# A change to a kernel

A Trainium2 kernel in raw Bass. Each change is traced through the code before it is run; then its result is given, and at the end why.

## The inputs

From the reference program:

~~~python
kernel_name = 'mk_seq_postln_d1_jaxref_r8_a4a2a6'
~~~

The reference program's inputs, by name, type and shape:

~~~text
L0_attn_x: float32 [8, 256, 128]
L0_attn_q_w: float32 [16, 64, 128]
L0_attn_q_b: float32 [16, 1, 64]
L0_attn_k_w: float32 [16, 64, 128]
L0_attn_k_b: float32 [16, 1, 64]
L0_attn_v_w: float32 [16, 64, 128]
L0_attn_v_b: float32 [16, 1, 64]
L0_attn_l_w: float32 [128, 1024]
L0_attn_l_b: float32 [1, 128]
L0_ffn_Wqkv: float32 [6, 128, 3072]
L0_ffn_q_scale: float32 [6, 64]
L0_ffn_k_scale: float32 [6, 64]
L0_ffn_Wo: float32 [6, 1024, 128]
L0_ffn_ln_g: float32 [6, 128]
L0_ffn_ln_b: float32 [6, 128]
L0_ffn_W1: float32 [6, 128, 682]
L0_ffn_b1: float32 [6, 682]
L0_ffn_W2: float32 [6, 341, 128]
L0_ffn_b2: float32 [6, 128]
~~~

## The kernel

This version passes the check below. Parts that the changes do not touch are left out, as marked.

~~~python
from contextlib import ExitStack
import numpy as np
import concourse.bass as bass
from concourse import mybir
F32 = mybir.dt.float32
BF16 = mybir.dt.bfloat16
I32 = mybir.dt.int32
ALU = mybir.AluOpType
ACT = mybir.ActivationFunctionType
AX = mybir.AxisListType
PARTS = 128
BATCHES, TOKENS, DIM = 8, 256, 128
HEADS, HEAD = 16, 64
INNER = HEADS * HEAD
PAIRS = HEADS // 2
LAYERS = 6
WINDOW = 32
TILES = TOKENS // PARTS
GROUPS = 4
PER_GROUP = HEADS // GROUPS
FF = int(DIM * 4 * 2 / 3)
FF_CHUNKS = [(0, 128), (128, 128), (256, FF - 256)]
UNITS = LAYERS * BATCHES
RING = 2 * BATCHES
EPS = 1e-5
RSQRT_BITS = 0x5F3759DF
QK_SCALE = 8.0
MASKED = -1e30
# ... lines 29 to 52 left out
    def __init__(self, n, par, count):
        self.n, self.par, self.count = n, par, count
        self.static = isinstance(n, int)
        self.live = not self.static or 0 <= n < count
    def back(self):
        return Unit(self.n - 1, 1 - self.par, self.count)
def lag(unit, s, k):
    return (unit, s - k) if s >= k else (unit.back(), s - k + 8)
def need(eng, sem, value):
    if not isinstance(value, int) or value > 0:
        eng.wait_ge(sem, value)
def over_units(eng, iteration, count, first, last):
    def at(i, par):
        iteration(Unit(i + 1, 1 - par, count), Unit(i, par, count), Unit(i - 1, 1 - par, count))
    for i in range(-1, first):
        at(i, i % 2)
    with eng.Fori(first, last, 2) as r:
        at(r, first % 2)
        at(r + 1, 1 - first % 2)
    for i in range(last, count + 2):
        at(i, i % 2)
def postln_kernel(nc, x, q_w, q_b, k_w, k_b, v_w, v_b, l_w, l_b, Wqkv, q_scale, k_scale, Wo,
# ... lines 75 to 77 left out
    with ctx:
        def sb(name, shape, dt=F32):
            return ctx.enter_context(nc.sbuf_tensor(name, shape, dt))
        def sem(name):
            return ctx.enter_context(nc.semaphore(name))
        psA = [ctx.enter_context(nc.psum_tensor(f"psA{i}", [PARTS, 512], F32)) for i in range(2)]
        psS = [ctx.enter_context(nc.psum_tensor(f"psS{i}", [PARTS, 512], F32)) for i in range(2)]
        psT = [ctx.enter_context(nc.psum_tensor(f"psT{i}", [PARTS, 512], F32)) for i in range(2)]
        psX = ctx.enter_context(nc.psum_tensor("psX", [PARTS, 512], F32))
        psC = ctx.enter_context(nc.psum_tensor("psC", [PARTS, 512], F32))
# ... lines 88 to 99 left out
        QB, KB, LB = 0, PAIRS, 2 * PAIRS
        LNG = LB + 1
# ... lines 102 to 107 left out
        X = sb("X", [PARTS, RING * TOKENS])
        x1 = sb("x1", [PARTS, BATCHES * TOKENS])
        arena = sb("arena", [PARTS, 8192])
        taken = [0]
        def part(columns, view=None, **sizes):
            ap = arena[:, taken[0]:taken[0] + columns]
            taken[0] += columns
            return ap.rearrange(view, **sizes) if view else ap
        wT = part(4 * INNER, "p (m n) -> p m n", m=4)
        xraw = part(BATCHES * TOKENS, "p (t d) -> p t d", d=DIM)
        raw_l = part(INNER, "p (c n) -> p c n", n=PARTS)
        vb = part(INNER)
# ... lines 120 to 123 left out
        PT = [part(512) for _ in range(2)]
        gate, hid = (part(3 * TOKENS, "p (c t) -> p c t", c=3) for _ in range(2))
        Sc = part(HEADS * WINDOW, "p (h k) -> p h k", k=WINDOW)[0:WINDOW]
        xn, xg = part(TOKENS), part(TOKENS)
        xs1 = [sb(f"xs1_{i}", [PARTS, TOKENS]) for i in range(2)]
        xs = [sb(f"xs{i}", [PARTS, TOKENS]) for i in range(2)]
        qT = [sb(f"qT{i}", [PARTS, PAIRS, TOKENS]) for i in range(2)]
        kT = [sb(f"kT{i}", [PARTS, PAIRS, TOKENS]) for i in range(2)]
        V = sb("V", [PARTS, 2, TILES, HEADS, HEAD])
        Vc_all = sb("Vc", [PARTS, 2 * HEADS * HEAD])
        Vc = Vc_all[0:WINDOW, :].rearrange("p (a h e) -> p a h e", a=2, e=HEAD)
        scales = Vc_all[:, 0:LAYERS * 4 * HEAD].rearrange("p (l j d) -> p l j d", l=LAYERS, j=4)
        cT = [sb(f"cT{i}", [PARTS, PAIRS, TOKENS]) for i in range(2)]
        n2 = [sb(f"n2{i}", [PARTS, 16]) for i in range(2)]
        rn = [sb(f"rn{i}", [PARTS, 16]) for i in range(2)]
        E = [sb(f"E{i}", [PARTS, 512]) for i in range(4)]
        mx = [sb(f"mx{i}", [PARTS, PER_GROUP]) for i in range(2)]
        nm = [sb(f"nm{i}", [PARTS, PER_GROUP]) for i in range(4)]
        sums = [sb(f"sums{i}", [PARTS, PER_GROUP]) for i in range(4)]
        corner_sums = sb("corner_sums", [WINDOW, PER_GROUP])
        rinv = [sb(f"rinv{i}", [PARTS, 4]) for i in range(4)]
        Vs = [sb(f"Vs{i}", [PARTS, 2, HEAD]) for i in range(4)]
        mc = sb("mc", [WINDOW, HEADS])
        Ec = [sb(f"Ec{i}", [WINDOW, 128]) for i in range(2)]
        PcT = [sb(f"PcT{i}", [WINDOW, 128]) for i in range(2)]
        xr = [sb(f"xr{i}", [PARTS, TOKENS]) for i in range(2)]
        xsh = [sb(f"xsh{i}", [PARTS, TOKENS]) for i in range(2)]
        csq = sb("csq", [PARTS, TOKENS])
        rstd = sb("rstd", [PARTS, TOKENS])
        var = sb("var", [PARTS, 16])
        rdev = sb("rdev", [PARTS, 16])
        guess = [sb(f"guess{i}", [PARTS, 16]) for i in range(2)]
        def quarters(t):
            return [t[:, 2 * k:2 * k + 2, :].rearrange("p c t -> p (c t)") for k in range(4)]
        y, y_squares, y_dev, yn, yo = (quarters(t) for t in (qT[0], kT[1], cT[0], qT[1], kT[0]))
        centred_y, spread_y = psS + psT, psA + [psX, psC]
        x_in = sem("x_in")
        raw_in = [sem(f"raw_in{i}") for i in range(4)]
        ident_in = sem("ident_in")
        const_in = sem("const_in")
        bias_in = sem("bias_in")
        param_in = sem("param_in")
        scale_in = sem("scale_in")
        wqkv_in = sem("wqkv_in")
# ... lines 168 to 172 left out
        sp_passed = sem("sp_passed")
        pool_passed = sem("pool_passed")
        act_passed = sem("act_passed")
        halves_ready = sem("halves_ready")
# ... lines 177 to 207 left out
        guarded = sem("guarded")
# ... lines 209 to 232 left out
        wo_done = sem("wo_done")
        resid = sem("resid")
        xsh_ready = sem("xsh_ready")
# ... lines 236 to 238 left out
        eps_added = sem("eps_added")
        rdev_done = sem("rdev_done")
        spread = sem("spread")
# ... lines 242 to 256 left out
        y_rdev = sem("y_rdev")
# ... lines 258 to 262 left out
        def bank1(s, j):
            return (psS, psT)[s % 2][j]
        def use_s(s):
            return s + 2 * (s > 3)
        CORNER_USE = 4
        def chunk_of(g, k):
            return 4 * (g // 2) + g % 2 + 2 * k
        def head_of(g, j):
            return 2 * PER_GROUP * (g // 2) + 2 * j + g % 2
        def table(layer, tile, which):
            return bass.ds(((layer * TILES + tile) * 4 + which) * HEAD, HEAD)
        def layer_of(n):
            if isinstance(n, int):
                return n // BATCHES
            return nc.s_assert_within(n >> 3, 0, LAYERS - 1, skip_runtime_bounds_check_because="a unit's number is under UNITS")
        def slot(u, first=0, count=TOKENS):
            return bass.ds((u & (RING - 1)) * TOKENS + first, count)
        def heads8(ap):
            return ap.rearrange("p (h d) -> p h d", d=HEAD)
        block = ctx.enter_context(nc.Block())
        @block.sync
        def _(sp):
# ... lines 285 to 291 left out
            for at, src in ((QB, q_b.rearrange("(c a) o p -> c (a o p)", a=2)), (KB, k_b.rearrange("(c a) o p -> c (a o p)", a=2)),
                            (LB, l_b), (LNG, ln_g), (LNB, ln_b), (B2, b2)):
                sp.dma_start(rows[at:at + src.shape[0], :], src).then_inc(param_in, 16)
            for c, (off, m) in enumerate(FF_CHUNKS):
                for k in range(2):
                    at = B1 + (3 * k + c) * LAYERS
                    sp.dma_start(rows[at:at + LAYERS, 0:m], b1[:, k * FF + off:k * FF + off + m]).then_inc(param_in, 16)
            sp.dma_start(vb[:, :], v_b.rearrange("h o p -> (o h p)").partition_broadcast(PARTS)).then_inc(bias_in, 16)
            for dst, src in ((mean, mean_d), (centre, centre_d), (band, band_d), (corner, corner_d), (rotary, rotary_d)):
# ... lines 301 to 308 left out
            def load_wqkv(layer):
                sp.dma_start(wqkv[:, bass.ds((layer & 1) * (3 * INNER), 3 * INNER)], Wqkv[bass.ds(layer, 1)].rearrange("o d n -> d (o n)")).then_inc(wqkv_in, 16)
            def load_wo(layer):
                heads = Wo[bass.ds(layer, 1)].rearrange("o (g a r p) d -> a p (o g) r d", g=GROUPS, a=2, r=2)
                for k in range(2):
                    for r in range(2):
                        sp.dma_start(wo[64 * k:64 * k + 64, r:PAIRS:2, :], heads[k][:, :, r, :]).then_inc(wo_in, 16)
            def load_w1(layer):
                sp.dma_start(w1[:, :], W1[bass.ds(layer, 1)].rearrange("o d n -> d (o n)")).then_inc(w1_in, 16)
            def load_w2(layer):
                sp.dma_start(w2[:, 0:2, :], W2[bass.ds(layer, 1), 0:256, :].rearrange("o (c p) d -> p (o c) d", p=PARTS)).then_inc(w2_in, 16)
                sp.dma_start(w2[0:FF - 256, 2, :], W2[bass.ds(layer, 1), 256:FF, :].rearrange("o p d -> p (o d)")).then_inc(w2_in, 16)
# ... lines 321 to 324 left out
            def corner_values(u):
                sp.wait_ge(v_stored, 4 * u + 2)
                sp.sem_inc(sp_passed, 1)
                need(sp, pv_done, 8 * u - 3)
                sp.sem_inc(sp_passed, 1)
                sp.dma_start(Vc[:, bass.ds(u & 1, 1)], V[PARTS - WINDOW:PARTS, bass.ds(u & 1, 1), 0]).then_inc(vc_in, 16)
# ... lines 331 to 336 left out
            def next_layer(layer, units, two_ahead):
                sp.wait_ge(wo_done, layer * BATCHES)
                sp.sem_inc(sp_passed, 1)
                load_wo(layer)
# ... lines 341 to 363 left out
        def _(pool):
            nc.gpsimd.memset(rows[:, :], 0.0).then_inc(cleared, 1)
            pool.wait_ge(const_in, 16 * 5)
            pool.wait_ge(scale_in, 16 * 6)
            rot = rotary[:, :].rearrange("p (t n) -> p t n", t=TILES)
            tab = tables[:, :].rearrange("p (l t n) -> p l t n", l=LAYERS, t=TILES)
            for layer in range(LAYERS):
                for tile in range(TILES):
                    nc.gpsimd.tensor_tensor(tab[:, layer, tile, :], rot[:, tile, :],
                                            scales[:, layer].rearrange("p a d -> p (a d)"), ALU.mult).then_inc(tables_ready, 1)
            def rsqrt(dst, src, t):
                pool.sem_inc(pool_passed, 1)
                nc.gpsimd.tensor_scalar(dst.bitcast(I32), src.bitcast(I32), -0.5, float(RSQRT_BITS), ALU.mult, ALU.add)
                for _ in range(3):
                    pool.drain()
                    nc.gpsimd.tensor_tensor(t, dst, dst, ALU.mult)
                    pool.drain()
                    nc.gpsimd.tensor_tensor(t, t, src, ALU.mult)
                    pool.drain()
                    nc.gpsimd.tensor_scalar(t, t, -0.5, 1.5, ALU.mult, ALU.add)
                    pool.drain()
                    last = nc.gpsimd.tensor_tensor(dst, dst, t, ALU.mult)
                return last
            def first_attention(a, b, c):
                if c.live:
                    pool.wait_ge(eps1, c.n + 1)
                    rsqrt(rdev[:, 0:2], var[:, 0:2], guess[0][:, 0:2]).then_inc(rdev1, 1)
            over_units(pool, first_attention, BATCHES, 2, BATCHES - 2)
            def iteration(a, b, c):
                for s in range(8):
                    if c.live and s == 5:
                        pool.wait_ge(eps_added, c.n + 1)
                        need(pool, spread, c.n)
                        rsqrt(rdev[:, 0:2], var[:, 0:2], guess[0][:, 0:2]).then_inc(rdev_done, 1)
                    if a.live:
                        pool.wait_ge(sin_done, 8 * a.n + s + 1)
                        nc.gpsimd.tensor_tensor(qs[s % 4][:, :], qs[s % 4][:, :], qc[s % 2][:, :], ALU.add).then_inc(added, 1)
                    if a.live and s % 2:
                        k = (s // 2) % 2
                        pool.wait_ge(guarded, 4 * a.n + s // 2 + 1)
                        rsqrt(rn[k][:, :], n2[k][:, :], guess[1][:, :])
                        pool.drain()
                        for j in range(2):
                            t = qs[(s - 1 + j) % 4]
                            nc.gpsimd.tensor_tensor(heads8(t[:, :]), heads8(t[:, :]), rn[k][:, 8 * j:8 * j + 8].unsqueeze(2).to_broadcast([PARTS, 8, HEAD]),
                                                    ALU.mult).then_inc(rotated, 1)
            pool.wait_ge(tables_ready, LAYERS * TILES)
            over_units(pool, iteration, UNITS, FIRST, LAST)
            pool.wait_ge(y_eps, 1)
            rsqrt(rdev[:, :], var[:, :], guess[0][:, :]).then_inc(y_rdev, 1)
        @block.tensor
        def _(pe):
            pe.wait_ge(ident_in, 16)
            for n in range(12):
                if n < 4:
                    pe.wait_ge(x_in, 16)
                elif n % 2 == 0:
                    pe.wait_ge(raw_in[(n - 4) // 2], 16)
                need(pe, turned_out, n - 1)
                for j in range(4):
                    src = xraw[:, 4 * n + j, :] if n < 4 else raw[(n - 4) // 2][:, 4 * (n % 2) + j, :]
                    mm = nc.tensor.transpose(psT[n % 2][:, 128 * j:128 * j + 128], src, ident[:, :])
                mm.then_inc(turned, 1)
            pe.wait_ge(param_in, 16 * 12)
            pe.wait_ge(turned_out, 11)
            nc.tensor.transpose(psT[0][:, 0:128], rows[:, :], ident[:, :]).then_inc(turned, 1)
            pe.wait_ge(turned_out, 13)
            def variances(bank, at, tiles, squares=csq):
                for t in range(tiles):
                    mm = nc.tensor.matmul(bank[:, at + t:at + t + 1], squares[:, 128 * t:128 * t + 128], mean[:, 0:1], start=True, stop=True)
                return mm
            def spread_out(bank, at, tiles, first=0):
                for t in range(tiles):
                    mm = nc.tensor.matmul(bank[:, at + 128 * t:at + 128 * t + 128], rdev[:, first + t:first + t + 1].to_broadcast([PARTS, PARTS]), ident[:, :], start=True, stop=True)
                return mm
            def first_attention(a, b, c):
                for s in range(8):
                    if b.live:
                        for j in range(2):
                            need(pe, exp1, 4 * (8 * b.n + s - 2) + 2 * j + 2)
                            if j == 0:
                                pe.wait_ge(qk1_stored, 8 * b.n + s + 1)
                            for t in range(2):
                                mm = nc.tensor.matmul(bank1(s, j)[:, 256 * t:256 * t + 256], kT[b.par][64 * j:64 * j + 64, s, 128 * t:128 * t + 128],
# ... lines 448 to 475 left out
                    if c.live and s == 2:
                        pe.wait_ge(resid1, c.n + 1)
                        nc.tensor.matmul(psC[:, 0:256], centre[:, :], xr[c.par][:, :], start=True, stop=True).then_inc(centred1, 1)
                    if c.live and s == 3:
                        pe.wait_ge(csq1, c.n + 1)
                        variances(psC, 256, 2).then_inc(var1, 1)
                    if c.live and s == 5:
                        pe.wait_ge(rdev1, c.n + 1)
                        spread_out(psC, 256, 2).then_inc(spread1, 1)
            pe.wait_ge(const_in, 16 * 5)
            over_units(pe, first_attention, BATCHES, 2, BATCHES - 2)
            def free_scores(b, k):
                u, k = (b.n, k - 2) if k >= 2 else (b.n - 1, k + 8)
                if CORNER_USE <= k < CORNER_USE + 2:
                    need(pe, corner_stored, 2 * u + k - CORNER_USE + 1)
                else:
                    need(pe, exped, 8 * u + (k if k < CORNER_USE else k - 2) + 1)
            def free_turn(kinds):
                for s_, unit, slot in kinds:
                    if unit.live:
                        need(pe, s_, 8 * unit.n + slot + 1)
            def iteration(a, b, c):
                for s in range(8):
# ... lines 499 to 503 left out
                    def turn_weights():
                        pe.wait_ge(weighted, 8 * bp2.n + sb2 + 1)
                        free_turn([(a_stored, ap1, sa1)] + ([(p_stored, bp4, sb4)] if b.static else []))
                        for j in range(PER_GROUP):
                            mm = nc.tensor.transpose(psT[s % 2][:, 128 * j:128 * j + 128], E[sb2 % 4][:, 128 * j:128 * j + 128], ident[:, :])
                        mm.then_inc(p_turned, 1)
# ... lines 510 to 521 left out
                    if b.live:
# ... lines 523 to 525 left out
                        if s < 4:
                            pe.wait_ge(a_stored, 8 * b.n + (2 if g < 2 else 4))
                        nc.tensor.matmul(psS[k][:, :], ident_h[:, :], band_h[:, :, :].rearrange("p h k -> p (h k)"), start=True, stop=False, skip_group_check=True)
                        for j in range(PER_GROUP):
# ... lines 530 to 545 left out
                    if c.live and s == 5:
                        pe.wait_ge(csq_done, c.n + 1)
                        variances(psC, 256, 2).then_inc(var_done, 1)
                    if a.live and s % 2:
                        w = s // 2
# ... lines 551 to 583 left out
            def feed_forward(a, c, c1, s):
                if c1.live and s == 0:
                    off, m = FF_CHUNKS[2]
                    need(pe, v_stored, 4 * a.n if not a.static else 4 * min(a.n, UNITS))
                    nc.tensor.matmul(psA[1][0:m, 0:256], w1[:, FF + off:FF + off + m], xg[:, :], start=True, stop=True)
                    nc.tensor.matmul(psA[1][0:m, 256:512], w1[:, off:off + m], xg[:, :], start=True, stop=True).then_inc(gates_done, 1)
                if c1.live and s == 1:
                    pe.wait_ge(gate_stored, 2 * c1.n + 1)
                    for k in range(2):
                        mm = nc.tensor.matmul(psC[:, 256 * k:256 * k + 256], w1[:, 128 * k:128 * k + 128], xg[:, :], start=True, stop=True)
                    mm.then_inc(a_done, 1)
                if c1.live and s == 2:
# ... lines 596 to 607 left out
                    pe.wait_ge(wo_in, (layer_of(c.n) + 1) * 64)
                    need(pe, hid_done, 2 * c.n)
                if s == 2 or s == 3:
                    for h in range(4 * (s - 2), 4 * (s - 2) + 4):
                        mm = nc.tensor.matmul(psC[:, 0:256], wo[:, h, :], cT[c.par][:, h, :], start=h == 0, stop=h == PAIRS - 1)
                if s == 3:
                    mm.then_inc(wo_done, 1)
                if s == 4:
                    pe.wait_ge(xsh_ready, c.n + 1)
                    nc.tensor.matmul(psC[:, 0:256], centre[:, :], xsh[c.par][:, :], start=True, stop=True).then_inc(centred, 1)
                if s == 6:
                    pe.wait_ge(rdev_done, c.n + 1)
                    spread_out(psC, 256, 2).then_inc(spread, 1)
                if s == 7:
                    pe.wait_ge(xg_done, c.n + 1)
                    pe.wait_ge(w1_in, (layer_of(c.n) + 1) * 16)
                    for k in range(2):
                        mm = nc.tensor.matmul(psC[:, 256 * k:256 * k + 256], w1[:, FF + 128 * k:FF + 128 * k + 128], xg[:, :], start=True, stop=True)
                    mm.then_inc(gates_done, 1)
            pe.wait_ge(x_written, BATCHES)
            pe.wait_ge(halves_ready, 7)
            over_units(pe, iteration, UNITS, FIRST, LAST)
            for k in range(4):
                pe.wait_ge(y_ready, k + 1)
                nc.tensor.matmul(centred_y[k][:, :], centre[:, :], y[k], start=True, stop=True).then_inc(y_centred, 1)
            for k in range(4):
                pe.wait_ge(y_sq, k + 1)
                variances(psC, 4 * k, 4, y_squares[k]).then_inc(y_var, 1)
            pe.wait_ge(y_rdev, 1)
            for k in range(4):
                spread_out(spread_y[k], 0, 4, 4 * k).then_inc(y_spread, 1)
            for k in range(4):
                pe.wait_ge(y_normed, k + 1)
# ... lines 641 to 644 left out
        def _(act):
            for n in range(12):
                act.wait_ge(turned, n + 1)
                dst = X[:, BATCHES * TOKENS + 512 * n:BATCHES * TOKENS + 512 * n + 512] if n < 4 else wT[:, (n - 4) // 2, 512 * (n % 2):512 * (n % 2) + 512]
                nc.scalar.copy(dst, psT[n % 2][:, :]).then_inc(turned_out, 1)
            act.wait_ge(turned, 13)
            nc.scalar.copy(cols[:, :], psT[0][:, 0:128]).then_inc(turned_out, 1)
            act.wait_ge(turned_out, 13)
            def first_attention(a, b, c):
                for s in range(8):
# ... lines 655 to 660 left out
                    if ub.live and ub is not b or (ub.live and s):
                        act.wait_ge(pv1, 2 * (8 * ub.n + sb_) + 2)
                        need(act, wl_done, ub.n - 1)
                        nc.scalar.copy(cT[ub.par][:, sb_, :], psX[:, 0:256]).then_inc(ctx1, 1)
                    if b.live:
                        for j in range(2):
# ... lines 667 to 672 left out
                    if c.live and s == 2:
                        act.wait_ge(centred1, c.n + 1)
                        need(act, var1, c.n)
                        nc.scalar.activation(csq[:, 0:256], psC[:, 0:256], ACT.Square).then_inc(csq1, 1)
                    if c.live and s == 6:
                        act.wait_ge(spread1, c.n + 1)
                        need(act, x_written, c.n)
                        nc.scalar.copy(rstd[:, 0:256], psC[:, 256:512]).then_inc(rstd1, 1)
            over_units(act, first_attention, BATCHES, 2, BATCHES - 2)
            def feed_forward(c, c1, s):
                if c1.live and s == 0:
                    act.wait_ge(gates_done, 2 * c1.n + 1)
                    act.sem_inc(act_passed, 1)
                    need(act, hid_done, 2 * c1.n)
                    act.sem_inc(act_passed, 1)
                    for k in range(2):
                        ins = nc.scalar.activation(gate[:, k, :], psC[:, 256 * k:256 * k + 256], ACT.Identity, bias=cols[:, bass.ds(layer_of(c1.n) + B1 + (3 + k) * LAYERS, 1)])
                    ins.then_inc(gate_stored, 1)
                if c1.live and s == 1:
                    m = FF_CHUNKS[2][1]
                    act.wait_ge(gates_done, 2 * c1.n + 2)
                    act.sem_inc(act_passed, 1)
                    need(act, w2_done, c1.n)
                    act.sem_inc(act_passed, 1)
                    nc.scalar.activation(gate[0:m, 2, :], psA[1][0:m, 0:256], ACT.Identity, bias=cols[0:m, bass.ds(layer_of(c1.n) + B1 + 5 * LAYERS, 1)])
                    nc.scalar.activation(hid[0:m, 2, :], psA[1][0:m, 256:512], ACT.Identity, bias=cols[0:m, bass.ds(layer_of(c1.n) + B1 + 2 * LAYERS, 1)]).then_inc(gate_stored, 1)
            def iteration(a, b, c):
                for s in range(8):
                    feed_forward(c, c.back(), s)
                    if b.live and s == 4:
                        need(act, corner_shifted, 4 * b.n)
                        for r in range(2):
                            act.wait_ge(corner_maxed, 2 * b.n + r + 1)
                            nc.scalar.copy(Sc[:, PAIRS * r:PAIRS * r + PAIRS, :].rearrange("p h k -> p (h k)"), psS[r][0:WINDOW, 0:256]).then_inc(corner_stored, 1)
                    bp2, sb2 = lag(b, s, 2)
                    if bp2.live:
                        act.wait_ge(p_turned, 8 * bp2.n + sb2 + 1)
                        need(act, pv_done, 8 * bp2.n + sb2 - 1)
                        nc.scalar.copy(PT[sb2 % 2][:, :], psT[s % 2][:, :]).then_inc(p_stored, 1)
                    if a.live:
                        act.wait_ge(proj_done, 12 * a.n + s + s // 2 + 1)
                        need(act, summed, 8 * a.n + s - 1)
                        nc.scalar.activation(sq[s % 2][:, :], psA[0][:, :], ACT.Square).then_inc(squared, 1)
                    if c.live and s == 4:
                        act.wait_ge(resid, c.n + 1)
                        nc.scalar.copy(xsh[c.par][0:64, :], xr[c.par][0:64, :])
                        nc.scalar.copy(xsh[c.par][64:128, 1:TOKENS], xr[c.par][64:128, 0:TOKENS - 1]).then_inc(xsh_ready, 1)
                    apa, sa = lag(a, s, 3)
                    def store_turned():
                        tile, half, which = sa // 4, (sa // 2) % 2, sa % 2
                        act.wait_ge(a_turned, 8 * apa.n + sa + 1)
                        need(act, scored, 10 * (apa.n - 1))
                        dst = (kT if which else qT)[apa.par]
                        nc.scalar.copy(dst[:, 4 * half:4 * half + 4, 128 * tile:128 * tile + 128],
                                       psT[(s + 1) % 2][:, :].rearrange("p (c t) -> p c t", c=4)).then_inc(a_stored, 1)
                    if apa.live and s % 2 == 0:
                        store_turned()
                    if b.live:
                        k = use_s(s) % 2
                        act.wait_ge(maxed, 12 * b.n + s + 1 + max(s - 3, 0))
                        for j in range(PER_GROUP):
                            ins = nc.scalar.activation(E[s % 4][:, 128 * j:128 * j + 128], psS[k][:, 128 * j:128 * j + 128], ACT.Exp, bias=mx[s % 2][:, j:j + 1],
# ... lines 735 to 739 left out
                    if a.live and s % 2:
                        w = s // 2
                        act.wait_ge(proj_done, 12 * a.n + 3 * w + 3)
                        need(act, pv_done, 8 * (a.n - 1))
                        nc.scalar.copy(V[:, a.par, w // 2, 8 * (w % 2):8 * (w % 2) + 8, 0:HEAD], heads8(psA[1][:, :])).then_inc(v_stored, 1)
                    if apa.live and s % 2:
                        store_turned()
                    if c.live and s == 4:
                        act.wait_ge(centred, c.n + 1)
                        need(act, var_done, c.n)
                        nc.scalar.activation(csq[:, 0:256], psC[:, 0:256], ACT.Square).then_inc(csq_done, 1)
                    if c.live and s == 6:
                        act.wait_ge(spread, c.n + 1)
                        need(act, xn_done, c.n)
                        nc.scalar.copy(rstd[:, 0:256], psC[:, 256:512]).then_inc(rstd_done, 1)
                    if bp2.live:
                        tile, g = sb2 // 4, sb2 % 4
# ... lines 757 to 766 left out
            act.wait_ge(x_written, BATCHES)
            nc.scalar.copy(x1[:, :], X[:, 0:BATCHES * TOKENS]).then_inc(x1_kept, 1)
            over_units(act, iteration, UNITS, FIRST, LAST)
            for k in range(4):
                act.wait_ge(y_centred, k + 1)
                nc.scalar.activation(y_squares[k], centred_y[k][:, :], ACT.Square).then_inc(y_sq, 1)
            for k in range(4):
                act.wait_ge(y_spread, k + 1)
                nc.scalar.copy(y_dev[k], spread_y[k][:, :]).then_inc(y_rstd, 1)
            for k in range(4):
                act.wait_ge(y_turned, k + 1)
                nc.scalar.copy(yo[k], centred_y[k][:, :]).then_inc(y_out, 1)
        @block.vector
        def _(dve):
# ... lines 781 to 787 left out
            def first_input(u, par):
                need(dve, proj1, 12 * (u - 1))
                nc.vector.tensor_copy(xs1[par][:, :], X[:, slot(u + BATCHES)]).then_inc(xs1_ready, 1)
            def first_attention(a, b, c):
                for s in range(8):
                    if c.live and s == 2:
                        dve.wait_ge(wl_done, c.n + 1)
                        nc.vector.scalar_tensor_tensor(out=xr[c.par][:, :], in0=psC[:, 0:256], scalar=lb[:, :], in1=X[:, slot(c.n + BATCHES)],
                                                       op0=ALU.add, op1=ALU.add).then_inc(resid1, 1)
                    if c.live and s == 4:
                        dve.wait_ge(var1, c.n + 1)
                        nc.vector.tensor_scalar(var[:, 0:2], psC[:, 256:258], EPS, None, ALU.add).then_inc(eps1, 1)
                    if c.live and s == 7:
                        dve.wait_ge(rstd1, c.n + 1)
                        nc.vector.tensor_tensor(X[:, slot(c.n)], psC[:, 0:256], rstd[:, 0:256], ALU.mult).then_inc(x_written, 1)
                    if b.live:
                        for j in range(2):
                            i = 2 * (8 * b.n + s) + j
                            dve.wait_ge(score1, i + 1)
                            nc.vector.tensor_reduce(mx[j][:, 0:2], bank1(s, j)[:, :].rearrange("p (t q) -> p t q", t=2), AX.X, ALU.max).then_inc(max1, 1)
                            dve.wait_ge(max1, i + 1)
                            need(dve, exp1, 4 * (8 * b.n + s - 2) + 2 * j + 2)
                            nc.vector.tensor_scalar(nm[2 * (s % 2) + j][:, 0:2], mx[j][:, 0:2], -(HEAD ** -0.5), None, ALU.mult).then_inc(nm1, 1)
                    if a.live and s % 2:
                        w = s // 2
                        dve.wait_ge(proj1, 12 * a.n + 3 * w + 3)
                        dve.wait_ge(bias_in, 16)
                        nc.vector.tensor_tensor(V[:, a.par, w // 2, 8 * (w % 2):8 * (w % 2) + 8, 0:HEAD], heads8(psA[1][:, :]),
                                                heads8(vb[:, 512 * (w % 2):512 * (w % 2) + 512]), ALU.add).then_inc(v1_stored, 1)
                    if b.live:
                        for j in range(2):
# ... lines 819 to 832 left out
            def unit_input(u, par):
                need(dve, proj_done, 12 * (u - 1))
                dve.wait_ge(x_written, u + 1)
                nc.vector.tensor_copy(xs[par][0:64, :], X[0:64, slot(u)])
                nc.vector.tensor_copy(xs[par][64:128, 1:TOKENS], X[64:128, slot(u, 0, TOKENS - 1)]).then_inc(xs_ready, 1)
            def feed_forward(c, c1, s):
                if c1.live and s == 3:
                    dve.wait_ge(w2_done, c1.n + 1)
                    nc.vector.scalar_tensor_tensor(out=X[:, slot(c1.n + BATCHES)], in0=psA[1][:, 0:256],
                                                   scalar=cols[:, bass.ds(layer_of(c1.n) + B2, 1)], in1=xr[c1.par][:, :], op0=ALU.add, op1=ALU.add).then_inc(x_written, 1)
                if not c.live:
                    return
                if s == 7:
                    normalise(c)
            def normalise(c):
                dve.wait_ge(rstd_done, c.n + 1)
                nc.vector.tensor_tensor(xn[:, :], psC[:, 0:256], rstd[:, 0:256], ALU.mult).then_inc(xn_done, 1)
                dve.wait_ge(xn_done, c.n + 1)
                need(dve, a_done, c.n)
                nc.vector.tensor_scalar(xg[:, :], xn[:, :], cols[:, bass.ds(layer_of(c.n) + LNG, 1)], cols[:, bass.ds(layer_of(c.n) + LNB, 1)], ALU.mult, ALU.add).then_inc(xg_done, 1)
            def iteration(a, b, c):
                for s in range(8):
                    feed_forward(c, c.back(), s)
                    if b.live and s == 4:
                        for r in range(2):
                            dve.wait_ge(scored, 10 * b.n + CORNER_USE + r + 1)
                            nc.vector.tensor_reduce(mc[:, PAIRS * r:PAIRS * r + PAIRS], psS[r][0:WINDOW, 0:256].rearrange("p (h k) -> p h k", k=WINDOW),
                                                    AX.X, ALU.max, negate=True).then_inc(corner_maxed, 1)
                    bp1, sb1 = lag(b, s, 1)
                    e, ec = E[sb1 % 4], Ec[sb1 % 2][:, :].rearrange("p (h k) -> p h k", k=WINDOW)
                    i1, ci = 8 * bp1.n + sb1, 4 * bp1.n + sb1 - 4
                    if bp1.live and sb1 >= 4:
                        dve.wait_ge(corner_exped, ci + 1)
                        nc.vector.tensor_reduce(corner_sums[:, :], ec, AX.X, ALU.add).then_inc(corner_summed, 1)
                    if b.live:
                        m, g = mx[s % 2], s % 4
                        dve.wait_ge(scored, 10 * b.n + use_s(s) + 1)
                        nc.vector.tensor_reduce(m[:, :], heads4(psS[use_s(s) % 2][:, :]), AX.X, ALU.max, negate=True).then_inc(maxed, 1)
                    if c.live and s == 4:
                        dve.wait_ge(wo_done, c.n + 1)
                        nc.vector.tensor_tensor(xr[c.par][:, :], psC[:, 0:256], X[:, slot(c.n)], ALU.add).then_inc(resid, 1)
                    if bp1.live:
                        dve.wait_ge(exped, i1 + 1)
                        if sb1 >= 4:
                            dve.wait_ge(corner_summed, ci + 1)
                            nc.vector.tensor_tensor(sums[sb1 % 4][0:WINDOW, :], sums[sb1 % 4][0:WINDOW, :], corner_sums[:, :], ALU.add).then_inc(sums_whole, 1)
                    if b.live and s >= 4:
                        dve.wait_ge(maxed, 12 * b.n + 2 * s - 3)
                        dve.wait_ge(corner_maxed, 2 * b.n + 2)
                        nc.vector.tensor_tensor(m[0:WINDOW, :], m[0:WINDOW, :], mc[:, kept(g)], ALU.min).then_inc(maxed, 1)
                    if bp1.live:
                        if sb1 >= 4:
                            dve.wait_ge(sums_whole, ci + 1)
                        nc.vector.reciprocal(rinv[sb1 % 2][:, :], sums[sb1 % 4][:, :]).then_inc(recip_done, 1)
                    if b.live and s >= 4:
# ... lines 888 to 890 left out
                        nc.vector.tensor_tensor(Ec[s % 2][:, :].rearrange("p (h k) -> p h k", k=WINDOW), Sc[:, kept(g), :],
                                                m[0:WINDOW, :].unsqueeze(2).to_broadcast([WINDOW, PER_GROUP, WINDOW]), ALU.add).then_inc(corner_shifted, 1)
                    if bp1.live:
                        dve.wait_ge(recip_done, i1 + 1)
# ... lines 895 to 904 left out
                    if c1.live and s == 2:
                        m = FF_CHUNKS[2][1]
                        dve.wait_ge(gelu_done, 2 * c1.n + 1)
                        nc.vector.tensor_tensor(hid[0:m, 2, :], hid[0:m, 2, :], gate[0:m, 2, :], ALU.mult).then_inc(hid2_done, 1)
                        for k in range(2):
                            dve.wait_ge(a_done, c1.n + 1)
                            dve.wait_ge(gelu_done, 2 * c1.n + 2)
                            nc.vector.scalar_tensor_tensor(out=hid[:, k, :], in0=psC[:, 256 * k:256 * k + 256], scalar=cols[:, bass.ds(layer_of(c1.n) + B1 + k * LAYERS, 1)],
                                                           in1=gate[:, k, :], op0=ALU.add, op1=ALU.mult).then_inc(hid_done, 1)
                    if c.live and s == 5:
                        dve.wait_ge(var_done, c.n + 1)
                        need(dve, rdev_done, c.n)
                        nc.vector.tensor_scalar(var[:, 0:2], psC[:, 256:258], EPS, None, ALU.add).then_inc(eps_added, 1)
                    if a.live:
                        tile, which = s // 4, s % 2
                        i = 8 * a.n + s
                        rotated_half = heads8(psA[0][:, :]).rearrange("p h (a d) -> p h a d", a=2)[:, :, ::-1, :]
                        dve.wait_ge(squared, i + 1)
                        need(dve, added, i - 1)
                        nc.vector.tensor_tensor(heads8(qc[s % 2][:, :]), heads8(psA[0][:, :]),
                                                tables[:, table(layer_of(a.n), tile, 2 * which)].unsqueeze(1).to_broadcast([PARTS, 8, HEAD]), ALU.mult).then_inc(cos_done, 1)
                        need(dve, a_turned, i - 3)
                        nc.vector.tensor_tensor(heads8(qs[s % 4][:, :]).rearrange("p h (a d) -> p h a d", a=2), rotated_half,
                                                tables[:, table(layer_of(a.n), tile, 2 * which + 1)].rearrange("p (o a d) -> p o a d", o=1, a=2)
                                                .to_broadcast([PARTS, 8, 2, HEAD // 2]), ALU.mult).then_inc(sin_done, 1)
                        norms = n2[(s // 2) % 2]
                        need(dve, rotated, i - 3 - s % 2)
                        nc.vector.tensor_reduce(norms[:, 8 * which:8 * which + 8], heads8(sq[s % 2][:, :]), AX.X, ALU.add).then_inc(summed, 1)
                        if which:
                            dve.wait_ge(summed, i + 1)
                            nc.vector.tensor_scalar(norms[:, :], norms[:, :], 1e-24, None, ALU.max).then_inc(guarded, 1)
                    if s == 6 and (not a.static or 0 < a.n + 1 < UNITS):
                        unit_input(a.n + 1, 1 - a.par)
            def kept(g):
                at = PAIRS * (g % 2) + PER_GROUP * (g // 2)
                return slice(at, at + PER_GROUP)
            def heads4(ap):
                return ap.rearrange("p (h k) -> p h k", k=PARTS)
            dve.wait_ge(x_written, BATCHES)
            dve.wait_ge(x1_kept, 1)
            dve.wait_ge(tables_ready, LAYERS * TILES)
            unit_input(0, 0)
            over_units(dve, iteration, UNITS, FIRST, LAST)
            dve.wait_ge(x_written, UNITS + BATCHES)
            for k in range(4):
                nc.vector.tensor_tensor(y[k], X[:, 512 * k:512 * k + 512], x1[:, 512 * k:512 * k + 512], ALU.add).then_inc(y_ready, 1)
            dve.wait_ge(y_var, 4)
            nc.vector.tensor_scalar(var[:, :], psC[:, 0:16], EPS, None, ALU.add).then_inc(y_eps, 1)
            for k in range(4):
                dve.wait_ge(y_rstd, k + 1)
                nc.vector.tensor_tensor(yn[k], centred_y[k][:, :], y_dev[k], ALU.mult).then_inc(y_normed, 1)
FIRST, LAST = 2, UNITS - 2
_INS = ["L0_attn_x", "L0_attn_q_w", "L0_attn_q_b", "L0_attn_k_w", "L0_attn_k_b", "L0_attn_v_w", "L0_attn_v_b", "L0_attn_l_w", "L0_attn_l_b",
        "L0_ffn_Wqkv", "L0_ffn_q_scale", "L0_ffn_k_scale", "L0_ffn_Wo", "L0_ffn_ln_g", "L0_ffn_ln_b", "L0_ffn_W1", "L0_ffn_b1", "L0_ffn_W2", "L0_ffn_b2"]
def kernel(**inputs):
# ... lines 960 to 964 left out
    for name, a in given + [(f"const_{n}_dram", a) for n, a in constants().items()]:
# ... lines 966 to 968 left out
        args.append(nc.dram_tensor(name, a.shape, mybir.dt.from_np(a.dtype), kind="ExternalInput").ap())
    args.append(nc.dram_tensor("out_0_dram", (BATCHES, TOKENS, DIM), F32, kind="ExternalOutput").ap())
# ... lines 971 to 974 left out
~~~

## The check

Each version is built for the chip and then run in the instruction-level simulator with its race detector on. The run must end, and the outputs must be finite and agree with the reference within bounds. A version can fail by a data race, a semaphore race, a deadlock, NaN or inf, wrong values, a read of memory that it has not written, or a refusal by the build. The simulator fills memory that was never written with NaN and refuses most reads of bytes that still belong to an earlier tile.

## Change 1, to the kernel above

~~~diff
--- before.py
+++ after.py
@@ -134,8 +134,8 @@
         Vc = Vc_all[0:WINDOW, :].rearrange("p (a h e) -> p a h e", a=2, e=HEAD)
         scales = Vc_all[:, 0:LAYERS * 4 * HEAD].rearrange("p (l j d) -> p l j d", l=LAYERS, j=4)
         cT = [sb(f"cT{i}", [PARTS, PAIRS, TOKENS]) for i in range(2)]
-        n2 = [sb(f"n2{i}", [PARTS, 16]) for i in range(2)]
-        rn = [sb(f"rn{i}", [PARTS, 16]) for i in range(2)]
+        n2 = [sb(f"n2{i}", [PARTS, HEADS + TILES]) for i in range(2)]
+        rn = [sb(f"rn{i}", [PARTS, HEADS + TILES]) for i in range(2)]
         E = [sb(f"E{i}", [PARTS, 512]) for i in range(4)]
         mx = [sb(f"mx{i}", [PARTS, PER_GROUP]) for i in range(2)]
         nm = [sb(f"nm{i}", [PARTS, PER_GROUP]) for i in range(4)]
@@ -152,7 +152,7 @@
         rstd = sb("rstd", [PARTS, TOKENS])
         var = sb("var", [PARTS, 16])
         rdev = sb("rdev", [PARTS, 16])
-        guess = [sb(f"guess{i}", [PARTS, 16]) for i in range(2)]
+        guess = [sb(f"guess{i}", [PARTS, HEADS + TILES]) for i in range(2)]
         def quarters(t):
             return [t[:, 2 * k:2 * k + 2, :].rearrange("p c t -> p (c t)") for k in range(4)]
         y, y_squares, y_dev, yn, yo = (quarters(t) for t in (qT[0], kT[1], cT[0], qT[1], kT[0]))
@@ -391,18 +391,27 @@
             over_units(pool, first_attention, BATCHES, 2, BATCHES - 2)
             def iteration(a, b, c):
                 for s in range(8):
-                    if c.live and s == 5:
+                    if a.live and s % 2:
+                        k, joint = (s // 2) % 2, c.live and s == 5
+                        if joint:
+                            pool.wait_ge(eps_added, c.n + 1)
+                            pool.sem_inc(pool_passed, 1)
+                            need(pool, spread, c.n)
+                            pool.sem_inc(pool_passed, 1)
+                        n = HEADS + TILES if joint else HEADS
+                        pool.wait_ge(guarded, 4 * a.n + s // 2 + 1)
+                        last = rsqrt(rn[k][:, 0:n], n2[k][:, 0:n], guess[1][:, 0:n])
+                        if joint:
+                            last.then_inc(rdev_done, 1)
+                    elif c.live and s == 5:
                         pool.wait_ge(eps_added, c.n + 1)
                         need(pool, spread, c.n)
                         rsqrt(rdev[:, 0:2], var[:, 0:2], guess[0][:, 0:2]).then_inc(rdev_done, 1)
                     if a.live:
                         pool.wait_ge(sin_done, 8 * a.n + s + 1)
                         nc.gpsimd.tensor_tensor(qs[s % 4][:, :], qs[s % 4][:, :], qc[s % 2][:, :], ALU.add).then_inc(added, 1)
+                        pool.drain()
                     if a.live and s % 2:
-                        k = (s // 2) % 2
-                        pool.wait_ge(guarded, 4 * a.n + s // 2 + 1)
-                        rsqrt(rn[k][:, :], n2[k][:, :], guess[1][:, :])
-                        pool.drain()
                         for j in range(2):
                             t = qs[(s - 1 + j) % 4]
                             nc.gpsimd.tensor_tensor(heads8(t[:, :]), heads8(t[:, :]), rn[k][:, 8 * j:8 * j + 8].unsqueeze(2).to_broadcast([PARTS, 8, HEAD]),
@@ -410,7 +419,7 @@
             pool.wait_ge(tables_ready, LAYERS * TILES)
             over_units(pool, iteration, UNITS, FIRST, LAST)
             pool.wait_ge(y_eps, 1)
-            rsqrt(rdev[:, :], var[:, :], guess[0][:, :]).then_inc(y_rdev, 1)
+            rsqrt(rdev[:, :], var[:, :], guess[0][:, 0:16]).then_inc(y_rdev, 1)
         @block.tensor
         def _(pe):
             pe.wait_ge(ident_in, 16)
@@ -432,7 +441,7 @@
                 for t in range(tiles):
                     mm = nc.tensor.matmul(bank[:, at + t:at + t + 1], squares[:, 128 * t:128 * t + 128], mean[:, 0:1], start=True, stop=True)
                 return mm
-            def spread_out(bank, at, tiles, first=0):
+            def spread_out(bank, at, tiles, first=0, rdev=rdev):
                 for t in range(tiles):
                     mm = nc.tensor.matmul(bank[:, at + 128 * t:at + 128 * t + 128], rdev[:, first + t:first + t + 1].to_broadcast([PARTS, PARTS]), ident[:, :], start=True, stop=True)
                 return mm
@@ -617,7 +626,7 @@
                     nc.tensor.matmul(psC[:, 0:256], centre[:, :], xsh[c.par][:, :], start=True, stop=True).then_inc(centred, 1)
                 if s == 6:
                     pe.wait_ge(rdev_done, c.n + 1)
-                    spread_out(psC, 256, 2).then_inc(spread, 1)
+                    spread_out(psC, 256, 2, 0, rn[0][:, HEADS:HEADS + TILES] if a.live else rdev).then_inc(spread, 1)
                 if s == 7:
                     pe.wait_ge(xg_done, c.n + 1)
                     pe.wait_ge(w1_in, (layer_of(c.n) + 1) * 16)
@@ -704,6 +713,10 @@
                         for r in range(2):
                             act.wait_ge(corner_maxed, 2 * b.n + r + 1)
                             nc.scalar.copy(Sc[:, PAIRS * r:PAIRS * r + PAIRS, :].rearrange("p h k -> p (h k)"), psS[r][0:WINDOW, 0:256]).then_inc(corner_stored, 1)
+                    if c.live and s == 4:
+                        act.wait_ge(resid, c.n + 1)
+                        nc.scalar.copy(xsh[c.par][0:64, :], xr[c.par][0:64, :])
+                        nc.scalar.copy(xsh[c.par][64:128, 1:TOKENS], xr[c.par][64:128, 0:TOKENS - 1]).then_inc(xsh_ready, 1)
                     bp2, sb2 = lag(b, s, 2)
                     if bp2.live:
                         act.wait_ge(p_turned, 8 * bp2.n + sb2 + 1)
@@ -713,10 +726,6 @@
                         act.wait_ge(proj_done, 12 * a.n + s + s // 2 + 1)
                         need(act, summed, 8 * a.n + s - 1)
                         nc.scalar.activation(sq[s % 2][:, :], psA[0][:, :], ACT.Square).then_inc(squared, 1)
-                    if c.live and s == 4:
-                        act.wait_ge(resid, c.n + 1)
-                        nc.scalar.copy(xsh[c.par][0:64, :], xr[c.par][0:64, :])
-                        nc.scalar.copy(xsh[c.par][64:128, 1:TOKENS], xr[c.par][64:128, 0:TOKENS - 1]).then_inc(xsh_ready, 1)
                     apa, sa = lag(a, s, 3)
                     def store_turned():
                         tile, half, which = sa // 4, (sa // 2) % 2, sa % 2
@@ -864,13 +873,13 @@
                     if bp1.live and sb1 >= 4:
                         dve.wait_ge(corner_exped, ci + 1)
                         nc.vector.tensor_reduce(corner_sums[:, :], ec, AX.X, ALU.add).then_inc(corner_summed, 1)
+                    if c.live and s == 4:
+                        dve.wait_ge(wo_done, c.n + 1)
+                        nc.vector.tensor_tensor(xr[c.par][:, :], psC[:, 0:256], X[:, slot(c.n)], ALU.add).then_inc(resid, 1)
                     if b.live:
                         m, g = mx[s % 2], s % 4
                         dve.wait_ge(scored, 10 * b.n + use_s(s) + 1)
                         nc.vector.tensor_reduce(m[:, :], heads4(psS[use_s(s) % 2][:, :]), AX.X, ALU.max, negate=True).then_inc(maxed, 1)
-                    if c.live and s == 4:
-                        dve.wait_ge(wo_done, c.n + 1)
-                        nc.vector.tensor_tensor(xr[c.par][:, :], psC[:, 0:256], X[:, slot(c.n)], ALU.add).then_inc(resid, 1)
                     if bp1.live:
                         dve.wait_ge(exped, i1 + 1)
                         if sb1 >= 4:
@@ -914,7 +923,7 @@
                     if c.live and s == 5:
                         dve.wait_ge(var_done, c.n + 1)
                         need(dve, rdev_done, c.n)
-                        nc.vector.tensor_scalar(var[:, 0:2], psC[:, 256:258], EPS, None, ALU.add).then_inc(eps_added, 1)
+                        nc.vector.tensor_scalar(n2[0][:, HEADS:HEADS + TILES] if a.live else var[:, 0:2], psC[:, 256:258], EPS, None, ALU.add).then_inc(eps_added, 1)
                     if a.live:
                         tile, which = s // 4, s % 2
                         i = 8 * a.n + s
~~~

### Trace

1. Hunks in order.
   - `n2`, `rn` and `guess` grow from 16 to `HEADS + TILES` = 18 columns.
   - Pool `iteration`: `rsqrt` on `rn[k]`/`n2[k]` moves ahead of the `added` add. At s=5 with both units live it takes 18 columns and signals `rdev_done`. A `drain` follows the add.
   - The final `rsqrt` slices `guess[0][:, 0:16]`.
   - `spread_out` gains an `rdev` parameter, and s=6 reads `rn[0][:, 16:18]` if `a.live`.
   - Scalar: the `xsh` copies at s=4 move ahead of `p_stored` and `squared`.
   - Vector: `resid` at s=4 moves ahead of the `maxed` reduce.
   - Vector: the EPS add writes `n2[0][:, 16:18]` if `a.live`.

2. Growth is 2 columns in six tensors, 8 bytes per partition each, 48 bytes in all. That is small. `guess[0]` also serves the first-attention calls as `guess[0][:, 0:2]`, which still fits. The final call uses `rdev[:, :]` and `var[:, :]`, both 16 wide, with a 16-wide scratch, so the shapes agree.

3. Does the joint case choose the same buffer on all engines? At s=5, `k = (5 // 2) % 2` = 0, so Pool reads `n2[0]` and writes `rn[0]`. The Vector engine writes `n2[0][:, 16:18]` under `c.live` and `a.live`; TensorE reads `rn[0][:, 16:18]` under the same pair. With c=0, a=2: all joint. With c=45, a=47: joint. With c=46, a=48 is not live: all three use `var`/`rdev`. The choices agree.

4. Can Pool wait for ever by taking `guarded` before its add? At a=2, s=5 it waits `guarded` >= 11. The Vector side at i=21 needs `added` >= 20, which covers adds through s=3 (16+4); Pool has also made the s=4 add, 21 in all. `a_turned` >= 18 concerns steps 0 and 1, and `rotated` >= 17 comes from s=1. Neither needs the s=5 add. `squared` >= 22 needs `proj_done` >= 24+5+2+1 = 32, the projection of s=5. The lines issuing that projection are left out; the count's place in the q, k, v order puts it at s=5, ahead of the s=6 wait on `rdev_done`. No cycle appears in the printed lines.

5. Is the product safe after the reorder? `last` writes `rn[k]`; then comes the add on `qs[s % 4]`, then `pool.drain()`, then the `rotated` multiplies. The drain covers both `rn[k]` and the new sum. The even step's add also has its drain. The previous readers of `rn[0]` are the multiplies four steps back, with drains between. The other `rsqrt` scratch use is separated by drains as well.

6. Is the reuse of columns 16:18 of `rn[0]` ordered? Pool waits `spread` >= c.n before overwriting, so TensorE has finished reading unit c.n-1. At s=1 Pool writes only `0:16`, which leaves the joint columns alone. TensorE's s=6 waits `rdev_done` >= c.n+1, attached to the last Pool write. For `n2[0]`, the Vector engine waits `rdev_done` >= c.n before its write, and Pool waits `eps_added` and `guarded` before its read.

7. Do the moves at s=4 close a cycle or lose a wait? The Vector `resid` waits `wo_done` >= c.n+1, which TensorE posts at s=3. The scalar copy waits `resid`, and TensorE's s=4 matmul waits `xsh_ready` before overwriting `psC[:, 0:256]`. The waits moved together with their instructions. The corner reduces and copies still come first on both engines, and `resid` no longer waits behind `maxed`. Nothing printed makes the s=3 output projection depend on the s=4 max.

8. Which unchanged lines take the whole of a widened tensor? In the Vector block, `norms = n2[(s // 2) % 2]`, and the reduces write `norms[:, 8 * which:8 * which + 8]`, that is columns 0:8 and 8:16. Then comes `nc.vector.tensor_scalar(norms[:, :], norms[:, :], 1e-24, None, ALU.max)`. That slice now has 18 columns. The diff leaves this line alone.

9. Who writes columns 16:18 before that read? At a=0, s=1, `n2[0]` has received columns 0:8 at s=0 and 8:16 at s=1. The only printed writer of 16:18 is the EPS add, which needs `c.live` at s=5, so its first trip into `n2[0]` is c=0, a=2. The first guard reads `n2[0][:, 16:18]` two units earlier. At s=3 the guard reads `n2[1][:, 16:18]`, which no printed line ever writes. The opening lines of the Vector block are left out; no printed line fills these columns, and the 16-wide version had no need of such a fill.

10. Does the read matter to values? By the joint trip at a=2, s=5, the EPS add has written `n2[0][:, 16:18]`; the guard then takes the max with 1e-24, which leaves variance plus 1e-5 alone. Pool reads only `0:16` on every other trip. So the stray columns do not flow into an output. The fault is the read itself: the bytes are NaN fill, and the instruction reads them as an operand at the very first guard.

11. Is the EPS write ordered with the in-place guard on the same engine? At s=5 it precedes `summed`, and `dve.wait_ge(summed, i + 1)` stands before the guard. The Trainium skill calls the VectorE queue strict FIFO, while warning that its drain does not protect a read after a write; here a completed later instruction is waited on. At the next unit's s=1, the guard's rewrite of 16:18 follows `rotated` >= 8a.n-3, which comes after Pool's s=5 `rsqrt`.

12. Weighing: the new handshakes close in the printed lines. The widened `norms[:, :]` reads two never-written columns at a=0, s=1 on every schedule, before any joint use. The forecast is a read of unwritten memory; a report worded as NaN on the way is the nearest alternative, and a pass would need an unseen fill or a simulator that tolerates the operand.

Verdict before the run: it reads memory that it has not written, or goes out of bounds (chance of passing: 12 in 100).

### Result

The version read memory that it had not written, or went out of bounds.

~~~text
RuntimeError: Attempt to read data for sbuf tensor n20 (id: 37) accessed memory that's partially uninitialized
~~~

## Trying a fix

Steps 8 and 9 found this fault: `n20` is `n2[0]`, widened to 18 columns, and the guard at `a.n` = 0, s=1 reads 16:18, which nothing printed has written. The repair must keep the guard on its 16 norm columns; filling the others would only feed it stray data.

~~~diff
--- before.py
+++ after.py
@@ -942,5 +942,5 @@
                         if which:
                             dve.wait_ge(summed, i + 1)
-                            nc.vector.tensor_scalar(norms[:, :], norms[:, :], 1e-24, None, ALU.max).then_inc(guarded, 1)
+                            nc.vector.tensor_scalar(norms[:, 0:HEADS], norms[:, 0:HEADS], 1e-24, None, ALU.max).then_inc(guarded, 1)
                     if s == 6 and (not a.static or 0 < a.n + 1 < UNITS):
                         unit_input(a.n + 1, 1 - a.par)
~~~

The guard now reads only columns that the two reduces wrote. Columns 16:18 are first read by Pool's joint `rsqrt`, after `eps_added`, and are rewritten only after `rdev_done`, so the narrower guard drops no needed order. No count or space total changes. The remaining risk is a fault that the first one hid: a wait cycle or semaphore race from the reordered s=4 and s=5 work, resting partly on left-out lines. A pass is more likely. Chance of passing: 82 in 100.

The patched version passed the check.

The run confirms that the one-line patch cures the fault: the guard leaves the joint columns alone. The same line serves both `n2` buffers, so no second place needs mending. It adds no wait and gives up no part of the change. The try's "must" is too strict: by the code, a fill of columns 16:18 of both `n2` tensors before the first guard would also have removed the unwritten read, though no run of that is shown. That the reordered waits hold is shown for the simulator's check alone, since no chip run of the patched version is shown.

## Why change 1 failed

The deciding rule comes from the simulator's message: a Vector engine read such as the guard's that covers partly uninitialized bytes is refused, whether or not the values reach an output. Before the change the tensor was 16 wide and the two reduces filled both halves, so `norms[:, :]` took in nothing else. By the code the objection is the checker's alone, since each joint trip has a fresh EPS write first. No chip run of the failing version is shown.

The trace in hindsight. The forecast was right. Steps 8 and 9 decided it, and both the message and the passing patched version bear them out.

Step 9 has false words: "The only printed writer of 16:18 is the EPS add" and, for `n2[1]`, "which no printed line ever writes". The failing guard works in place and also writes columns 16:18, of both tensors; step 11 itself speaks of its rewrite. That write comes with the read, so the finding stands.

Steps 4 and 9 leaned on left-out lines, the projection order and the Vector opening. The error settles the doubt about an unseen fill of `n2[0]`; the patched version's pass shows that the simulator accepted the remaining handshakes.

To carry over. When a change widens a scratch tensor to carry extra columns, look for every unchanged whole-tensor slice of it, aliases such as `norms` included, and check that the new columns are written before the first such read.
